# A change to a kernel

A Trainium2 kernel in raw Bass. Each change is traced through the code before it is run; then its result is given, and at the end why.

## The inputs

From the reference program:

~~~python
kernel_name = 'mk_flamingo_gated_d1_seqx_r4_bb9a1c'
~~~

The reference program's inputs, by name, type and shape:

~~~text
x: float32 [4, 1024, 256]
ctx_1024: float32 [4, 154, 256]
mask_BxS2_bk0: bool [4, 154]
g_xattn: float32 [1]
g_ffn: float32 [1]
L0_xattn_rms_scale: float32 [256]
L0_xattn_q_w: float32 [4, 256, 64]
L0_xattn_kv_w: float32 [2, 1, 256, 64]
L0_xattn_out_w: float32 [4, 64, 256]
L0_ffn_W1: float32 [1024, 256]
L0_ffn_b1: float32 [1024]
L0_ffn_W2: float32 [256, 1024]
L0_ffn_b2: float32 [256]
~~~

## The kernel

This version passes the check below. Parts that the changes do not touch are left out, as marked.

~~~python
from contextlib import ExitStack
import numpy as np
import concourse.bass as bass
from concourse import mybir
F32 = mybir.dt.float32
F32R = mybir.dt.float32r
U8 = mybir.dt.uint8
ALU = mybir.AluOpType
ACT = mybir.ActivationFunctionType
AX = mybir.AxisListType
P = 128
LN_EPS = 1e-5
# ... lines 13 to 15 left out
def flamingo_block(nc, x, ctx_main, ctx_tail, mask, gates, rms_scale, wq, wk, wv, wo, w1t, b1, w2t, b2,
                   rope_q_cos, rope_q_sin, rope_k_cos, rope_k_sin, ident, out):
    B, T, D = x.shape
    H = wo.shape[1]
    C = wo.shape[0]
    S = mask.shape[1]
    F = w1t.shape[1]
    KD = D // P
    NT = 4
    GT = NT * P
    NG = B * T // GT
    NF = F // P
    TAIL = S - P
    TP = 32
    HP = H // 2
    CT = B + 1
    assert H * TP == P and B * TP == P and 2 * C == P and NG == 2 * B and KD == 2
    x_g = x.rearrange("b (h t p) d -> (b h) p t d", h=2, t=NT)
    out_g = out.rearrange("b (h t p) d -> (b h) p t d", h=2, t=NT)
    with ExitStack() as ctx:
        def sb(name, shape, dt=F32):
            return ctx.enter_context(nc.sbuf_tensor(name, shape, dt))
        def sem(name):
            return ctx.enter_context(nc.semaphore(name))
        ident_sb = sb("ident_sb", [P, P])
# ... lines 41 to 43 left out
        gate = sb("gate", [P, 2])
# ... lines 45 to 48 left out
        scale_raw = sb("scale_raw", [P, KD])
        scale1 = sb("scale1", [P, KD])
        wq_hi = sb("wq_hi", [P, KD, H * C], F32R)
        wq_lo = sb("wq_lo", [P, KD, H * C], F32R)
        wkv_raw = sb("wkv_raw", [P, KD, 3, C])
        wkv_s = sb("wkv_s", [P, KD, 3, C])
        wo_raw = sb("wo_raw", [P, H, D])
        w_tern = [sb("w1_tern", [P, KD * F], F32R), sb("w2_tern", [P, NF * D], F32R)]
# ... lines 57 to 59 left out
        b1_sb = sb("b1_sb", [P, NF])
        b2_gated = sb("b2_gated", [P, D])
        mask_u8 = sb("mask_u8", [P, B, S], U8)
        mask_bias = sb("mask_bias", [P, B, S])
        mask_now = sb("mask_now", [P, S])
# ... lines 65 to 72 left out
        vw_hi = sb("vw_hi", [P, B, H + 1, D], F32R)
        vw_lo = sb("vw_lo", [P, B, H + 1, D], F32R)
        x_sb = [sb(f"x_sb{p}", [P, NT, D]) for p in range(2)]
        bn1 = sb("bn1", [P, NT, 6])
        mv1 = sb("mv1", [P, NT, 2])
        ve1 = sb("ve1", [P, NT])
        r1 = sb("r1", [P, NT])
        xn = sb("xn", [P, NT, D])
        xnT_hi = sb("xnT_hi", [P, KD, GT], F32R)
        xnT_lo = sb("xnT_lo", [P, KD, GT], F32R)
        q_cos = [sb(f"q_cos{j}", [P, D]) for j in range(2)]
        q_sin = [sb(f"q_sin{j}", [P, D]) for j in range(2)]
        qT_hi = [sb(f"qT_hi{j}", [P, HP, P], F32R) for j in range(2)]
        qT_lo = [sb(f"qT_lo{j}", [P, HP, P], F32R) for j in range(2)]
# ... lines 87 to 90 left out
        pT_hi = [sb(f"pT_hi{j}", [P, H + 1, P], F32R) for j in range(2)]
        pT_lo = [sb(f"pT_lo{j}", [P, H + 1, P], F32R) for j in range(2)]
# ... lines 93 to 96 left out
        x1nT_hi = sb("x1nT_hi", [P, KD, GT], F32R)
        x1nT_lo = sb("x1nT_lo", [P, KD, GT], F32R)
        prob = [sb(f"prob{t}", [P, H, S]) for t in range(NT)]
        prob_tail = sb("prob_tail", [P, NT, H, TP])
        x1_both = sb("x1_both", [P, 2 * NT * D])
        x1 = [x1_both[:, NT * D * p:NT * D * (p + 1)].rearrange("p (t d) -> p t d", t=NT) for p in range(2)]
        x1n = xn
        h_all = sb("h_all", [P, 4 * GT])
        h_act = [h_all[:, GT * j:GT * (j + 1)] for j in range(4)]
        hT_hi = sb("hT_hi", [P, NF, GT], F32R)
        hT_lo = sb("hT_lo", [P, NF, GT], F32R)
# ... lines 108 to 113 left out
        w2_raw = sb("w2_raw", [P, NF * D])
        of_x1, of_w2 = Borrow(x1_both), Borrow(w2_raw)
        of_hi = Borrow(hT_hi[:].rearrange("p c t -> p (c t)"))
        of_lo = Borrow(hT_lo[:].rearrange("p c t -> p (c t)"))
        ctx_flat = of_w2.take(CT * D)
        ctx_sb = ctx_flat.rearrange("p (t d) -> p t d", t=CT)
        ctx_nT = ctx_flat.rearrange("p (k s) -> p k s", k=KD)
        k_rot = of_w2.take(CT * P).rearrange("p (t j c) -> p t j c", t=CT, j=2)
        ctx_n = of_x1.take(CT * D).rearrange("p (t d) -> p t d", t=CT)
        b2_raw = of_x1.take(D)
        k_a, k_b = (s_neg[j][:].rearrange("p h s -> p (h s)")[:, 0:CT * C].rearrange("p (t j c) -> p t j c", t=CT, j=2)
                    for j in range(2))
        wq_s = prob[0][:].rearrange("p h s -> p (h s)")[:, 0:KD * H * C].rearrange("p (k n) -> p k n", k=KD)
        wq_raw = of_x1.take(KD * H * C).rearrange("p (k n) -> p k n", k=KD)
# ... lines 128 to 130 left out
        w_abs = of_lo.take(KD * F)
        wo_hi = of_lo.take(H * D).rearrange("p (h d) -> p h d", h=H)
        wo_lo = of_lo.take(H * D).rearrange("p (h d) -> p h d", h=H)
        w_raw = [h_all, w2_raw]
        w_low = x1_both[:, NT * D:]
        def psum(name):
            return [ctx.enter_context(nc.psum_tensor(f"{name}{j}", [P, 512], F32)) for j in range(2)]
        ps_t, ps_m, ps_s, ps_h = psum("ps_t"), psum("ps_m"), psum("ps_s"), psum("ps_h")
        ctx_in, tab_in, wkv_in, wq_in, wo_in, w_in, gate_in, mask_in, b2_in, ident_in, rope_in = (
            sem(n) for n in ("ctx_in", "tab_in", "wkv_in", "wq_in", "wo_in", "w_in", "gate_in", "mask_in",
                             "b2_in", "ident_in", "rope_in"))
        x_in = [sem("x_in0"), sem("x_in1")]
        out_done = [sem("out_done0"), sem("out_done1")]
        const_set, ctx_zeroed, zeros_set, gate_set = (
            sem(n) for n in ("const_set", "ctx_zeroed", "zeros_set", "gate_set"))
        ctx_bn_done, ctx_stats, ctx_ms_done, ctx_rstd, ctx_normed, ctxT_filled, ctxT_copied = (
            sem(n) for n in ("ctx_bn_done", "ctx_stats", "ctx_ms_done", "ctx_rstd", "ctx_normed",
                             "ctxT_filled", "ctxT_copied"))
        scale1_set, wkv_scaled, wq_scaled, wq_hi_set, wq_set, wo_hi_set, wo_set = (
            sem(n) for n in ("scale1_set", "wkv_scaled", "wq_scaled", "wq_hi_set", "wq_set", "wo_hi_set", "wo_set"))
        k_filled, k_products, k_rotated, kT_filled, kk_hi_set, kk_set = (
            sem(n) for n in ("k_filled", "k_products", "k_rotated", "kT_filled", "kk_hi_set", "kk_set"))
        v_filled, v_hi_set, v_set, v_tail_set, vw_filled, vw_hi_set, vw_set = (
            sem(n) for n in ("v_filled", "v_hi_set", "v_set", "v_tail_set", "vw_filled", "vw_hi_set", "vw_set"))
        w_summed, w_total, w_scaled, w_thr_set, w_low_set, w_set, b2_set, mask_f_set, mask_now_set = (
            sem(n) for n in ("w_summed", "w_total", "w_scaled", "w_thr_set", "w_low_set", "w_set", "b2_set",
                             "mask_f_set", "mask_now_set"))
# ... lines 158 to 191 stand in the diff
            step(1, 1, 0)
            with eng.Fori(1, B - 1, 1) as b:
                step(b * 2, 0, b)
                step(b * 2 + 1, 1, b)
            for i in range(NG - 2, NG + 2):
                step(i, i % 2, i // 2)
        VW = [(b, h) for b in range(B) for h in (0, 2, None)]
        vw_banks = [ps_h[0], ps_h[1], ps_s[0], ps_s[1]]
        def vw_slot(dst, b, h):
            if h is None:
                return dst[:, b, H, :], slice(0, D)
            return dst[:, b, h:h + 2, :].rearrange("p a d -> p (a d)"), slice(0, 2 * D)
        def kk_parts(dst, rows, col):
            main = ps_s[0][rows, :].rearrange("p (b s) -> p b s", b=B)
            tails = ps_s[1][rows, 0:P].rearrange("p (b s) -> p b s", b=B)[:, :, 0:TAIL]
            return [(dst[rows, :, col:col + P], main), (dst[rows, :, col + P:col + S], tails)]
        block = ctx.enter_context(nc.Block())
        @block.sync
        def _(sp):
            sp.dma_start(ctx_sb[:, 0:B, :], ctx_main.rearrange("b p d -> p b d")).then_inc(ctx_in, 16)
            sp.wait_ge(ctx_zeroed, 1)
            for b in range(B):
                sp.dma_start(ctx_sb[TP * b:TP * b + TAIL, B, :], ctx_tail[b]).then_inc(ctx_in, 16)
            sp.dma_start(x_sb[0][:], x_g[0]).then_inc(x_in[0], 16)
            sp.dma_start(rq_cos[:], rope_q_cos).then_inc(rope_in, 16)
            sp.dma_start(rq_sin[:], rope_q_sin).then_inc(rope_in, 16)
            sp.dma_start(x_sb[1][:], x_g[1]).then_inc(x_in[1], 16)
            sp.dma_start(b1_sb[:], b1).then_inc(w_in, 16)
            sp.dma_start(w_raw[0][:].rearrange("p (k f) -> p k f", k=KD),
                         w1t.rearrange("(k p) f -> p k f", p=P)).then_inc(w_in, 16)
            sp.wait_ge(v_filled, 2)
            sp.wait_ge(kT_filled, 2)
            sp.dma_start(w_raw[1][:].rearrange("p (k f) -> p k f", k=NF),
                         w2t.rearrange("(k p) d -> p k d", p=P)).then_inc(w_in, 16)
# ... lines 226 to 232 stand in the diff
                    sp.dma_start(x_sb[p][:], x_g[i + 2]).then_inc(x_in[p], 16)
            loop(sp, step, lambda: None)
            for p in range(2):
                sp.wait_ge(out_done[p], 16 * B)
        @block.gpsimd
        def _(pool):
# ... lines 239 to 253 left out
            def rstd(ve, r, var_sem, rstd_sem, i):
                pool.wait_ge(var_sem, i + 1)
                pool.tensor_tensor(r[:], ve[:], neghalf[:, 0:NT], ALU.pow).then_inc(rstd_sem, 1)
            rstd(ve1, r1, ln1_var, ln1_rstd, 0)
            pool.memset(prob_tail[:], 0.0).then_inc(zeros_set, 1)
# ... lines 259 to 268 left out
            def step(i, p, b):
                att, nxt, f1, _ = has(i)
                def add_b2():
                    if f1:
                        pool.wait_ge(x1n_done, i * NT)
                        if isinstance(i, int) and i == 1:
                            pool.wait_ge(b2_set, 1)
                        b2s = b2_gated[:].rearrange("p (a d) -> p a d", a=1).to_broadcast([P, NT, D])
                        pool.tensor_tensor(x1[1 - p], x1[1 - p], b2s, ALU.add).then_inc(y_base, 1)
                if not att:
# ... lines 279 to 285 stand in the diff
                    pool.wait_ge(inv_done, i * NT + (t + 1))
                    inv = p_inv[:, t, :].rearrange("p (h a) -> p h a", a=1)
                    main, tail = prob[t][:, :, 0:P], prob[t][:, :, P:S]
                    pool.tensor_tensor(main, main, inv.to_broadcast([P, H, P]), ALU.mult)
                    pool.tensor_tensor(prob_tail[:, t, :, 0:TAIL], tail, inv.to_broadcast([P, H, TAIL]),
# ... lines 291 to 305 stand in the diff
        def _(act):
            act.dma_start(ident_sb[:], ident).then_inc(ident_in, 16)
            act.dma_start(scale_raw[:], rms_scale).then_inc(wkv_in, 16)
            act.dma_start(wkv_raw[:, :, 0, :], wk.rearrange("(k p) c -> p k c", p=P)).then_inc(wkv_in, 16)
# ... lines 310 to 317 left out
            nc.scalar.activation(gate[:], gate_raw[:], ACT.Tanh).then_inc(gate_set, 1)
            act.wait_ge(wo_in, 32)
            nc.scalar.activation(wo_hi[:], wo_raw[:], ACT.Copy).then_inc(wo_hi_set, 1)
            for k in range(KD):
                act.wait_ge(ctxT_filled, k + 1)
                nc.scalar.activation(ctx_nT[:, k, 0:B * P], ps_s[k][:], ACT.Copy).then_inc(ctxT_copied, 1)
            act.wait_ge(ctxT_filled, 3)
            nc.scalar.activation(ctx_nT[:, :, B * P:], ps_h[0][:, 0:KD * P].rearrange("p (k s) -> p k s", k=KD),
                                 ACT.Copy).then_inc(ctxT_copied, 1)
            def hi_part(n, dst, src):
# ... lines 328 to 334 stand in the diff
                nc.scalar.activation(v_tmp[C:P, cols], ps[C:P], ACT.Copy).then_inc(v_hi_set, 1)
            act.wait_ge(kT_filled, 2)
            act.wait_ge(zeros_set, 3)
            for half in range(2):
                rows = slice(C * half, C * (half + 1))
                for dst, src in kk_parts(kk_hi, rows, S * half):
                    nc.scalar.activation(dst, src, ACT.Copy).then_inc(kk_hi_set, 1)
            for n, (b, h) in enumerate(VW):
                act.wait_ge(vw_filled, n + 1)
                dst, cols = vw_slot(vw_hi, b, h)
                nc.scalar.activation(dst, vw_banks[n % 4][:, cols], ACT.Copy, scale=gate[:, 0:1]).then_inc(vw_hi_set, 1)
            act.wait_ge(w_in, 16 * 3)
            for m in range(2):
                if m:
                    act.wait_ge(w_summed, m)
                nc.scalar.activation(w_abs[:], w_raw[m][:, :], ACT.Abs, accum_out=w_sums[:, m:m + 1]).then_inc(w_summed, 1)
# ... lines 351 to 357 stand in the diff
                        e = nc.scalar.activation(prob[t][:, h, :], s_neg[t % 2][:, h, :], ACT.Exp,
                                                 bias=s_min[t % 2][:, h:h + 1], scale=-1.0,
                                                 accum_out=p_sum[:, t, h:h + 1])
                    e.then_inc(exp_done, 1)
# ... lines 362 to 411 stand in the diff
            dve.wait_ge(ctx_in, 16 * (B + 1))
            for t in range(CT):
                dve.bn_stats(ctx_bn[:, t, :], ctx_sb[:, t, :]).then_inc(ctx_bn_done, 1)
# ... lines 415 to 418 left out
            def sums1(i, p, b):
                dve.wait_ge(x_in[p], b * 16 + 16)
                for t in range(NT):
                    dve.bn_stats(bn1[:, t, :], x_sb[p][:, t, :]).then_inc(bn1_done, 1)
# ... lines 423 to 428 left out
            def variances1(i):
                variances(i, bn1, mv1, ln1_stats, ve1, ln1_var, 1.0 + RMS_EPS, LN_EPS * RMS_EPS)
            def variances2(i):
                variances(i, bn2, mv2, ln2_stats, ve2, ln2_var, 1.0, LN_EPS)
            def norm1(i, p):
                dve.wait_ge(ln1_rstd, i + 1)
                for t in range(NT):
                    dve.tensor_scalar(xn[:, t, :], x_sb[p][:, t, :], mv1[:, t, 0:1], r1[:, t:t + 1],
                                      ALU.subtract, ALU.mult).then_inc(xn_done, 1)
            def lo_part(n, dst, src, hi):
                dve.wait_ge(t_hi, n + 1)
                dve.tensor_tensor(dst, src, hi, ALU.subtract).then_inc(t_lo, 1)
# ... lines 441 to 443 left out
            for k in range(KD):
# ... lines 445 to 449 left out
            sums1(0, 0, 0)
            dve.wait_ge(bn1_done, NT)
            variances1(0)
            dve.wait_ge(wq_in, 16)
            for k in range(KD):
                dve.tensor_scalar(wq_s[:, k], wq_raw[:, k], scale1[:, k:k + 1], None, ALU.mult).then_inc(wq_scaled, 1)
            dve.wait_ge(wq_scaled, KD)
# ... lines 457 to 459 left out
            norm1(0, 0)
            dve.wait_ge(k_filled, 1)
            dve.wait_ge(tab_in, 32)
            kps = ps_h[1][:, 0:CT * C].rearrange("p (t j c) -> p t j c", t=CT, j=2)
# ... lines 464 to 466 left out
                                  ALU.mult).then_inc(k_products, 1)
            dve.wait_ge(k_products, 4)
            for j in range(2):
# ... lines 470 to 476 stand in the diff
            dve.wait_ge(kk_hi_set, 4)
            for half in range(2):
                rows = slice(C * half, C * (half + 1))
                for (dst, src), (hi, _) in zip(kk_parts(kk_lo, rows, S * half), kk_parts(kk_hi, rows, S * half)):
                    dve.tensor_tensor(dst, src, hi, ALU.subtract).then_inc(kk_set, 1)
            dve.wait_ge(mask_in, 16)
            dve.tensor_scalar(mask_bias[:], mask_u8[:], MASK_FILL, -MASK_FILL, ALU.mult, ALU.add).then_inc(mask_f_set, 1)
            dve.wait_ge(gate_set, 1)
            dve.wait_ge(b2_in, 16)
            dve.tensor_scalar(b2_gated[:], b2_raw, gate[:, 1:2], None, ALU.mult).then_inc(b2_set, 1)
            for n, (b, h) in enumerate(VW):
                dve.wait_ge(vw_hi_set, n + 1)
                hi, cols = vw_slot(vw_hi, b, h)
                dve.scalar_tensor_tensor(vw_slot(vw_lo, b, h)[0], vw_banks[n % 4][:, cols], gate[:, 0:1], hi,
# ... lines 491 to 493 left out
            def ternary():
                dve.wait_ge(w_total, 1)
                dve.tensor_scalar(w_scale[:], ps_h[0][:, 0:2], 1.0 / (D * F), 1e-8, ALU.mult,
# ... lines 497 to 501 left out
                for n in range(4):
                    m, cols = n // 2, slice(n % 2 * NT * D, (n % 2 + 1) * NT * D)
# ... lines 504 to 508 left out
                    dve.scalar_tensor_tensor(w_tern[m][:, cols], w_raw[m][:, cols], w_thr[:, 0, m:m + 1], w_low,
                                             ALU.is_gt, ALU.subtract).then_inc(w_set, 1)
            def step(i, p, b):
# ... lines 512 to 520 stand in the diff
                                      q.rearrange("p (a c) -> p a c", a=2 * H), cos, ALU.mult)
                    sin = rq_sin[:, pos].rearrange("p (a j) c -> p a j c", a=1).to_broadcast([P, H, 2, C // 2])
                    dve.tensor_tensor(q_sin[t % 2][:].rearrange("p (h j c) -> p h j c", h=H, j=2)[:, :, ::-1, :],
# ... lines 524 to 531 stand in the diff
                    dve.tensor_tensor(s[:, 0, :], ps_s[0][:, 0:S], mask_now[:], ALU.add).then_inc(s_first, 1)
                    for h in range(1, H):
                        dve.tensor_tensor_reduce(
                            s[:, h, :], ps_s[h // 2][:, S * (h % 2):S * (h % 2 + 1)], mask_now[:],
                            1.0, 3.4e38, ALU.add, ALU.min, least[:, h:h + 1])
                    dve.wait_ge(s_first, i * NT + (t + 1))
                    dve.tensor_reduce(least[:, 0:1], s[:, 0, :], AX.X, ALU.min).then_inc(s_masked, 1)
                def inverse(t):
                    dve.wait_ge(exp_done, i * NT + (t + 1))
                    dve.reciprocal(p_inv[:, t, :], p_sum[:, t, :]).then_inc(inv_done, 1)
# ... lines 542 to 564 stand in the diff
                def split_h(c):
                    if not f1:
# ... lines 567 to 645 stand in the diff
        def _(pe):
            def products(dst, pairs):
                for n, (lhs, rhs) in enumerate(pairs):
                    m = pe.matmul(dst, lhs, rhs, start=(n == 0), stop=(n == len(pairs) - 1))
                return m
            def transposed_tiles(n, dst, src, k):
                if not (isinstance(n, int) and n < 2):
                    pe.wait_ge(t_lo, n - 1)
                for t in range(NT):
                    m = pe.transpose(dst[:, P * t:P * (t + 1)], src[:, t, P * k:P * (k + 1)], ident_sb[:])
                m.then_inc(t_filled, 1)
            pe.wait_ge(ident_in, 16)
            pe.wait_ge(ctx_normed, CT)
            for k in range(KD):
                for t in range(B):
                    m = pe.transpose(ps_s[k][:, P * t:P * (t + 1)], ctx_n[:, t, P * k:P * (k + 1)], ident_sb[:])
                m.then_inc(ctxT_filled, 1)
            for k in range(KD):
                m = pe.transpose(ps_h[0][:, P * k:P * (k + 1)], ctx_n[:, B, P * k:P * (k + 1)], ident_sb[:])
# ... lines 665 to 671 stand in the diff
                m = products(ps_h[1][:, C * t:C * (t + 1)],
                             [(ctx_nT[:, k, P * t:P * (t + 1)], wkv_s[:, k, 0, :]) for k in range(KD)])
            m.then_inc(k_filled, 1)
            for cols, dst in ((slice(0, B * P), ps_m[0][:]), (slice(B * P, CT * P), ps_m[1][:, 0:P])):
                products(dst, [(wkv_s[:, k, 1:3, :].rearrange("p a c -> p (a c)"), ctx_nT[:, k, cols])
                               for k in range(KD)]).then_inc(v_filled, 1)
            pe.wait_ge(k_rotated, 2)
            for t in range(CT):
                dst = ps_s[0][:, P * t:P * (t + 1)] if t < B else ps_s[1][:, 0:P]
                m = pe.transpose(dst, k_rot[:, t].rearrange("p j c -> p (j c)"), ident_sb[:])
# ... lines 682 to 699 left out
            def sum_weights():
                pe.wait_ge(w_summed, 2)
                pe.wait_ge(const_set, 2)
                pe.matmul(ps_h[0][:, 0:2], ones_sb[:], w_sums[:], start=True, stop=True).then_inc(w_total, 1)
# ... lines 704 to 718 stand in the diff
                                   for a, w in ((xnT_hi, wq_hi), (xnT_hi, wq_lo), (xnT_lo, wq_hi))]
                             ).then_inc(m_filled, 1)
# ... lines 721 to 737 stand in the diff
                        m = products(ps_s[a][:, 0:2 * S],
                                     [(qT_hi[t % 2][:, a, :], kk_hi[:, b, :]), (qT_hi[t % 2][:, a, :], kk_lo[:, b, :]),
                                      (qT_lo[t % 2][:, a, :], kk_hi[:, b, :])])
                    m.then_inc(s_filled, 1)
                def p_T(t):
# ... lines 743 to 759 stand in the diff
                                   for a, w in ((hi, vw_hi), (hi, vw_lo), (lo, vw_hi))]).then_inc(m_filled, 1)
                def x1_T():
# ... lines 762 to 773 stand in the diff
                        pe.wait_ge(h_gelu, i * NF + (c - 1 - NF))
                    w = w_tern[0][:].rearrange("p (k f) -> p k f", k=KD)
                    products(ps_h[c % 2][:], [(w[:, k, P * c:P * (c + 1)], a[:, k, :]) for k in range(KD)
                                              for a in (x1nT_hi, x1nT_lo)]).then_inc(h_filled, 1)
                def ffn_out(t):
                    if not y:
                        return
                    if t == 0:
                        pe.wait_ge(h_split, i * NF - NF)
                    w = w_tern[1][:].rearrange("p (c d) -> p c d", c=NF)
# ... lines 784 to 793 stand in the diff
                q_T(1)
                scores(0)
                q(2)
                ffn_out(2)
# ... lines 798 to 825 stand in the diff
def _rotation(positions, half):
    timescale = np.float32(MAX_WAVELENGTH) ** (np.float32(1.0 / half) * np.arange(half, dtype=np.float32))
    angle = positions.astype(np.float32)[..., None] / timescale.astype(np.float32)
    return np.cos(angle).astype(np.float32), np.sin(angle).astype(np.float32)
def kernel(x, ctx_1024, mask_BxS2_bk0, g_xattn, g_ffn, L0_xattn_rms_scale, L0_xattn_q_w, L0_xattn_kv_w,
# ... lines 831 to 835 left out
    B, T, D = x.shape
    S = memory.shape[1]
    H, _, C = q_w.shape
    p, half = np.arange(P), C // 2
    q_cos, q_sin = _rotation(S + p[:, None] + P * np.arange(T // P)[None, :], half)
# ... lines 841 to 843 left out
    tables = {
        "rope_q_cos": q_cos, "rope_q_sin": np.stack([q_sin, -q_sin], 2),
# ... lines 846 to 848 left out
    arrays = {
# ... lines 850 to 853 left out
        "rms_scale": np.asarray(L0_xattn_rms_scale).reshape(D // P, P).T,
        "wq": q_w.transpose(1, 0, 2).reshape(D, H * C),
# ... lines 856 to 863 left out
    args = {name: nc.dram_tensor(f"in_{name}", a.shape, mybir.dt.from_np(a.dtype), kind="ExternalInput").ap()
            for name, a in arrays.items()}
    out = nc.dram_tensor("out_x", x.shape, F32, kind="ExternalOutput").ap()
# ... lines 867 to 869 left out
~~~

## The check

Each version is built for the chip and then run in the instruction-level simulator with its race detector on. The run must end, and the outputs must be finite and agree with the reference within bounds. A version can fail by a data race, a semaphore race, a deadlock, NaN or inf, wrong values, a read of memory that it has not written, or a refusal by the build. The simulator fills memory that was never written with NaN and refuses most reads of bytes that still belong to an earlier tile.

## Change 1, to the kernel above

~~~diff
--- before.py
+++ after.py
@@ -158,34 +158,39 @@
         t_filled, t_hi, t_lo = sem("t_filled"), sem("t_hi"), sem("t_lo")
         m_filled, m_read = sem("m_filled"), sem("m_read")
         s_filled, s_first, s_masked = sem("s_filled"), sem("s_first"), sem("s_masked")
-        h_filled, h_gelu, h_hi, h_split = sem("h_filled"), sem("h_gelu"), sem("h_hi"), sem("h_split")
+        h_filled, h_gelu, h_split = sem("h_filled"), sem("h_gelu"), sem("h_split")
         bn1_done, ln1_stats, ln1_var, ln1_rstd, xn_done = (
             sem(n) for n in ("bn1_done", "ln1_stats", "ln1_var", "ln1_rstd", "xn_done"))
         bn2_done, ln2_stats, ln2_var, ln2_rstd, x1n_done = (
             sem(n) for n in ("bn2_done", "ln2_stats", "ln2_var", "ln2_rstd", "x1n_done"))
         q_roped, exp_done, inv_done, prob_done, y_base = (
             sem(n) for n in ("q_roped", "exp_done", "inv_done", "prob_done", "y_base"))
-        T_SLOT = {"x1n": 0, "q": 2, "p": 6, "xn": 14}
-        def t_use(i, kind, k=0):
-            if isinstance(i, int) and i == NG:
-                return 16 * i - 2 + k
-            return i * 16 + (T_SLOT[kind] + k)
-        def t_bank(kind, k=0):
-            return ps_t[(T_SLOT[kind] + k) % 2]
-        M_SLOT = {"q": (0, 1, 4, 6), "y": (2, 3, 5, 7), "att": (8, 9, 10, 11)}
-        def m_use(i, kind, t):
-            if isinstance(i, int) and i < 2:
-                return 8 * i + {"q": 0, "att": 4}[kind] + t
-            if isinstance(i, int) and i >= NG:
-                return 12 * NG - 8 + 4 * (i - NG) + t
-            return i * 12 + (M_SLOT[kind][t] - 8)
-        def m_bank(i, kind, t):
-            alone = isinstance(i, int) and (i < 2 or i >= NG)
-            return ps_m[(t if alone else M_SLOT[kind][t]) % 2]
         def has(i):
             if not isinstance(i, int):
                 return True, True, True, True
             return i < NG, i + 1 < NG, 1 <= i <= NG, i >= 2
+        T_ORDER = ("q0", "q1", "q2", "x1n0", "x1n1", "q3", "p0", "tail0", "p1", "tail1", "xn0", "xn1",
+                   "p2", "tail2", "p3", "tail3")
+        M_ORDER = ("q0", "q1", "y0", "y1", "q2", "y2", "q3", "y3", "att0", "att1", "att2", "att3")
+        def present(order, i):
+            att, nxt, f1, y = has(i)
+            stage = {"q": att, "p": att, "tail": att, "att": att, "xn": nxt, "x1n": f1, "y": y}
+            return [u for u in order if stage[u[:-1]]]
+        def use(order, first, i, what):
+            if isinstance(i, int):
+                return first + sum(len(present(order, j)) for j in range(i)) + present(order, i).index(what)
+            ahead = use(order, first, 2, what) - 2 * len(order)
+            return i * len(order) + ahead
+        def t_use(i, what):
+            return use(T_ORDER, KD, i, what)
+        def m_use(i, what):
+            return use(M_ORDER, 0, i, what)
+        def bank(banks, uses, i, what):
+            return banks[uses(i if isinstance(i, int) else 2, what) % 2]
+        def t_bank(i, what):
+            return bank(ps_t, t_use, i, what)
+        def m_bank(i, what):
+            return bank(ps_m, m_use, i, what)
         def loop(eng, step, between):
             step(0, 0, 0)
             between()
@@ -226,7 +231,7 @@
             def step(i, p, b):
                 att, _, _, y = has(i)
                 if y:
-                    sp.wait_ge(m_read, m_use(i, "y", NT - 1) + 1)
+                    sp.wait_ge(m_read, m_use(i, f"y{NT - 1}") + 1)
                     sp.dma_start(out_g[i - 2], x1[p][:]).then_inc(out_done[p], 16)
                 if att and not (isinstance(i, int) and i + 2 >= NG):
                     sp.wait_ge(bn2_done, i * NT + NT)
@@ -279,7 +284,7 @@
                     add_b2()
                     return
                 def rope_add(t):
-                    pool.wait_ge(m_read, m_use(i, "q", t) + 1)
+                    pool.wait_ge(m_read, m_use(i, f"q{t}") + 1)
                     q = q_cos[t % 2]
                     pool.tensor_tensor(q[:], q[:], q_sin[t % 2][:], ALU.add).then_inc(q_roped, 1)
                 def normalise(t):
@@ -291,15 +296,15 @@
                                        ALU.mult).then_inc(prob_done, 1)
                 rope_add(0)
                 rope_add(1)
+                if nxt:
+                    rstd(ve1, r1, ln1_var, ln1_rstd, i + 1)
                 rope_add(2)
                 normalise(0)
                 rope_add(3)
-                add_b2()
                 normalise(1)
                 normalise(2)
-                if nxt:
-                    rstd(ve1, r1, ln1_var, ln1_rstd, i + 1)
                 normalise(3)
+                add_b2()
                 rstd(ve2, r2, ln2_var, ln2_rstd, i)
             loop(pool, step, lambda: None)
         @block.scalar
@@ -328,7 +333,7 @@
                 act.wait_ge(t_filled, n + 1)
                 nc.scalar.activation(dst, src, ACT.Copy).then_inc(t_hi, 1)
             for k in range(KD):
-                hi_part(k, xnT_hi[:, k, :], t_bank("xn", k)[:])
+                hi_part(k, xnT_hi[:, k, :], ps_t[k][:])
             for n, (cols, ps) in enumerate(((slice(0, B * P), ps_m[0][:]), (slice(B * P, CT * P), ps_m[1][:, 0:P]))):
                 act.wait_ge(v_filled, n + 1)
                 nc.scalar.activation(v_T[0:C, cols], ps[0:C], ACT.Copy).then_inc(v_hi_set, 1)
@@ -351,7 +356,7 @@
             def step(i, p, b):
                 att, nxt, f1, _ = has(i)
                 def q_hi(t):
-                    hi_part(t_use(i, "q", t), qT_hi[t % 2][:].rearrange("p a b -> p (a b)"), t_bank("q", t)[:, 0:D])
+                    hi_part(t_use(i, f"q{t}"), qT_hi[t % 2][:].rearrange("p a b -> p (a b)"), t_bank(i, f"q{t}")[:, 0:D])
                 def exps(t):
                     act.wait_ge(s_masked, i * NT + (t + 1))
                     for h in range(H):
@@ -362,50 +367,55 @@
                 def p_hi(t):
                     if t < 2:
                         if not (isinstance(i, int) and i == 0):
-                            act.wait_ge(m_filled, m_use(i - 1, "att", t + 2) + 1)
+                            act.wait_ge(m_filled, m_use(i - 1, f"att{t + 2}") + 1)
                     else:
-                        act.wait_ge(m_filled, m_use(i, "att", t - 2) + 1)
-                    hi_part(t_use(i, "p", 2 * t), pT_hi[t % 2][:, 0:H, :].rearrange("p h s -> p (h s)"),
-                            t_bank("p", 2 * t)[:])
-                    hi_part(t_use(i, "p", 2 * t + 1), pT_hi[t % 2][:, H, :], t_bank("p", 2 * t + 1)[:, 0:P])
+                        act.wait_ge(m_filled, m_use(i, f"att{t - 2}") + 1)
+                    hi_part(t_use(i, f"p{t}"), pT_hi[t % 2][:, 0:H, :].rearrange("p h s -> p (h s)"),
+                            t_bank(i, f"p{t}")[:])
+                    hi_part(t_use(i, f"tail{t}"), pT_hi[t % 2][:, H, :], t_bank(i, f"tail{t}")[:, 0:P])
                 def gelu(c):
                     if not f1:
                         return
                     act.wait_ge(h_filled, i * NF + (c + 1 - NF))
                     if not (isinstance(i, int) and i == 1 and c < 4):
                         act.wait_ge(h_split, i * NF + (c - 3 - NF))
-                    nc.scalar.activation(h_act[c % 4][:], ps_h[c % 2][:], ACT.Gelu,
-                                         bias=b1_sb[:, c:c + 1]).then_inc(h_gelu, 1)
-                if f1:
-                    for k in range(KD):
-                        hi_part(t_use(i, "x1n", k), x1nT_hi[:, k, :], t_bank("x1n", k)[:])
+                    for dst in (h_act[c % 4][:], hT_hi[:, c, :]):
+                        g = nc.scalar.activation(dst, ps_h[c % 2][:], ACT.Gelu, bias=b1_sb[:, c:c + 1])
+                    g.then_inc(h_gelu, 1)
+                def x1n_hi():
+                    if f1:
+                        for k in range(KD):
+                            hi_part(t_use(i, f"x1n{k}"), x1nT_hi[:, k, :], t_bank(i, f"x1n{k}")[:])
+                def xn_hi():
+                    if nxt:
+                        for k in range(KD):
+                            hi_part(t_use(i, f"xn{k}"), xnT_hi[:, k, :], t_bank(i, f"xn{k}")[:])
                 if att:
                     q_hi(0)
                     q_hi(1)
                     exps(0)
                     q_hi(2)
                     exps(1)
+                x1n_hi()
+                if att:
+                    exps(2)
                     q_hi(3)
-                    exps(2)
                     p_hi(0)
-                    exps(3)
                 gelu(0)
                 if att:
+                    exps(3)
                     p_hi(1)
+                xn_hi()
                 gelu(1)
+                gelu(2)
                 if att:
                     p_hi(2)
-                gelu(2)
+                gelu(3)
+                gelu(4)
                 if att:
                     p_hi(3)
-                gelu(3)
-                gelu(4)
-                gelu(5)
-                if nxt:
-                    for k in range(KD):
-                        hi_part(t_use(i, "xn", k), xnT_hi[:, k, :], t_bank("xn", k)[:])
-                gelu(6)
-                gelu(7)
+                for c in range(5, NF):
+                    gelu(c)
             loop(act, step, lambda: None)
         @block.vector
         def _(dve):
@@ -470,7 +480,7 @@
                 dve.tensor_tensor(k_rot[:, :, j, :], k_a[:].rearrange("p t j c -> p t (j c)"),
                                   k_b[:].rearrange("p t j c -> p t (j c)"), ALU.add).then_inc(k_rotated, 1)
             for k in range(KD):
-                lo_part(k, xnT_lo[:, k, :], t_bank("xn", k)[:], xnT_hi[:, k, :])
+                lo_part(k, xnT_lo[:, k, :], ps_t[k][:], xnT_hi[:, k, :])
             for n, (cols, ps) in enumerate(((slice(0, B * P), ps_m[0][:]), (slice(B * P, CT * P), ps_m[1][:, 0:P]))):
                 dve.wait_ge(v_hi_set, 2 * n + 2)
                 dve.tensor_tensor(v_T[C:P, cols], ps[C:P], v_tmp[C:P, cols], ALU.subtract).then_inc(v_set, 1)
@@ -512,9 +522,9 @@
                 att, nxt, f1, y = has(i)
                 first = isinstance(i, int) and i == 0
                 def rope(t):
-                    n = m_use(i, "q", t)
+                    n = m_use(i, f"q{t}")
                     dve.wait_ge(m_filled, n + 1)
-                    q = m_bank(i, "q", t)[:, 0:D]
+                    q = m_bank(i, f"q{t}")[:, 0:D]
                     pos = NT * p + t
                     cos = rq_cos[:, pos, :].rearrange("p (a c) -> p a c", a=1).to_broadcast([P, 2 * H, C // 2])
                     dve.tensor_tensor(q_cos[t % 2][:].rearrange("p (a c) -> p a c", a=2 * H),
@@ -524,8 +534,8 @@
                                       q.rearrange("p (h j c) -> p h j c", h=H, j=2), sin,
                                       ALU.mult).then_inc(m_read, 1)
                 def q_lo(t):
-                    lo_part(t_use(i, "q", t), qT_lo[t % 2][:].rearrange("p a b -> p (a b)"),
-                            t_bank("q", t)[:, 0:D], qT_hi[t % 2][:].rearrange("p a b -> p (a b)"))
+                    lo_part(t_use(i, f"q{t}"), qT_lo[t % 2][:].rearrange("p a b -> p (a b)"),
+                            t_bank(i, f"q{t}")[:, 0:D], qT_hi[t % 2][:].rearrange("p a b -> p (a b)"))
                 def mask_and_min(t):
                     dve.wait_ge(s_filled, i * NT + (t + 1))
                     s, least = s_neg[t % 2], s_min[t % 2]
@@ -542,23 +552,23 @@
                 def ffn_out(t):
                     if not y:
                         return
-                    n = m_use(i, "y", t)
+                    n = m_use(i, f"y{t}")
                     dve.wait_ge(m_filled, n + 1)
                     dve.wait_ge(y_base, i - 1)
                     ys = x1[p][:, t, :]
-                    dve.scalar_tensor_tensor(ys, m_bank(i, "y", t)[:, 0:D], gate[:, 1:2], ys,
+                    dve.scalar_tensor_tensor(ys, m_bank(i, f"y{t}")[:, 0:D], gate[:, 1:2], ys,
                                              ALU.mult, ALU.add).then_inc(m_read, 1)
                 def p_lo(t):
-                    lo_part(t_use(i, "p", 2 * t), pT_lo[t % 2][:, 0:H, :].rearrange("p h s -> p (h s)"),
-                            t_bank("p", 2 * t)[:], pT_hi[t % 2][:, 0:H, :].rearrange("p h s -> p (h s)"))
-                    lo_part(t_use(i, "p", 2 * t + 1), pT_lo[t % 2][:, H, :], t_bank("p", 2 * t + 1)[:, 0:P],
+                    lo_part(t_use(i, f"p{t}"), pT_lo[t % 2][:, 0:H, :].rearrange("p h s -> p (h s)"),
+                            t_bank(i, f"p{t}")[:], pT_hi[t % 2][:, 0:H, :].rearrange("p h s -> p (h s)"))
+                    lo_part(t_use(i, f"tail{t}"), pT_lo[t % 2][:, H, :], t_bank(i, f"tail{t}")[:, 0:P],
                             pT_hi[t % 2][:, H, :])
                 def residual(t):
-                    n = m_use(i, "att", t)
+                    n = m_use(i, f"att{t}")
                     dve.wait_ge(m_filled, n + 1)
                     if t == 0 and not (isinstance(i, int) and i < 2):
                         dve.wait_ge(out_done[p], b * 16)
-                    dve.tensor_tensor(x1[p][:, t, :], m_bank(i, "att", t)[:, 0:D], x_sb[p][:, t, :],
+                    dve.tensor_tensor(x1[p][:, t, :], m_bank(i, f"att{t}")[:, 0:D], x_sb[p][:, t, :],
                                       ALU.add).then_inc(m_read, 1)
                     dve.wait_ge(m_read, n + 1)
                     dve.bn_stats(bn2[:, t, :], x1[p][:, t, :]).then_inc(bn2_done, 1)
@@ -567,79 +577,80 @@
                         return
                     g = i * NF + (c + 1 - NF)
                     dve.wait_ge(h_gelu, g)
-                    dve.tensor_copy(hT_hi[:, c, :], h_act[c % 4][:]).then_inc(h_hi, 1)
-                    dve.wait_ge(h_hi, g)
                     dve.tensor_tensor(hT_lo[:, c, :], h_act[c % 4][:], hT_hi[:, c, :], ALU.subtract).then_inc(h_split, 1)
-                if att:
-                    if p == 0:
-                        dve.tensor_copy(mask_now[:], mask_bias[:, b, :]).then_inc(mask_now_set, 1)
-                    rope(0)
-                    rope(1)
-                if f1:
-                    for k in range(KD):
-                        lo_part(t_use(i, "x1n", k), x1nT_lo[:, k, :], t_bank("x1n", k)[:], x1nT_hi[:, k, :])
-                ffn_out(0)
-                if att:
-                    q_lo(0)
-                    if p == 0:
-                        dve.wait_ge(mask_now_set, b + 1)
-                ffn_out(1)
-                if att:
-                    q_lo(1)
-                    mask_and_min(0)
-                    rope(2)
-                ffn_out(2)
-                if att:
-                    q_lo(2)
-                    mask_and_min(1)
-                    inverse(0)
-                    rope(3)
-                ffn_out(3)
-                if att:
-                    q_lo(3)
-                    mask_and_min(2)
-                    inverse(1)
-                    mask_and_min(3)
-                    inverse(2)
-                if nxt:
-                    sums1(i + 1, 1 - p, b if p == 0 else b + 1)
-                    dve.wait_ge(bn1_done, i * NT + 2 * NT)
-                if att:
-                    p_lo(0)
+                def x1n_lo():
+                    if f1:
+                        for k in range(KD):
+                            lo_part(t_use(i, f"x1n{k}"), x1nT_lo[:, k, :], t_bank(i, f"x1n{k}")[:], x1nT_hi[:, k, :])
+                def xn_lo():
                     if nxt:
-                        variances1(i + 1)
-                    inverse(3)
-                split_h(0)
-                if att:
-                    residual(0)
-                    p_lo(1)
-                if nxt:
-                    norm1(i + 1, 1 - p)
-                split_h(1)
-                if att:
-                    residual(1)
-                    p_lo(2)
-                split_h(2)
-                if att:
-                    residual(2)
-                    p_lo(3)
-                split_h(3)
-                split_h(4)
-                if att:
-                    residual(3)
-                    dve.wait_ge(bn2_done, i * NT + NT)
-                split_h(5)
-                if att:
-                    variances2(i)
-                if nxt:
-                    for k in range(KD):
-                        lo_part(t_use(i, "xn", k), xnT_lo[:, k, :], t_bank("xn", k)[:], xnT_hi[:, k, :])
-                split_h(6)
-                if att:
+                        for k in range(KD):
+                            lo_part(t_use(i, f"xn{k}"), xnT_lo[:, k, :], t_bank(i, f"xn{k}")[:], xnT_hi[:, k, :])
+                def norm2():
                     dve.wait_ge(ln2_rstd, i + 1)
                     for t in range(NT):
                         dve.tensor_scalar(x1n[:, t, :], x1[p][:, t, :], mv2[:, t, 0:1], r2[:, t:t + 1],
                                           ALU.subtract, ALU.mult).then_inc(x1n_done, 1)
+                if not att:
+                    for t in range(NT - 1):
+                        ffn_out(t)
+                    x1n_lo()
+                    ffn_out(NT - 1)
+                    for c in range(NF):
+                        split_h(c)
+                    return
+                if p == 0:
+                    dve.tensor_copy(mask_now[:], mask_bias[:, b, :]).then_inc(mask_now_set, 1)
+                rope(0)
+                rope(1)
+                if nxt:
+                    sums1(i + 1, 1 - p, b if p == 0 else b + 1)
+                ffn_out(0)
+                if nxt:
+                    dve.wait_ge(bn1_done, i * NT + 2 * NT)
+                q_lo(0)
+                if nxt:
+                    variances1(i + 1)
+                ffn_out(1)
+                q_lo(1)
+                if p == 0:
+                    dve.wait_ge(mask_now_set, b + 1)
+                mask_and_min(0)
+                rope(2)
+                ffn_out(2)
+                q_lo(2)
+                mask_and_min(1)
+                inverse(0)
+                rope(3)
+                x1n_lo()
+                mask_and_min(2)
+                inverse(1)
+                ffn_out(3)
+                q_lo(3)
+                if nxt:
+                    norm1(i + 1, 1 - p)
+                p_lo(0)
+                mask_and_min(3)
+                inverse(2)
+                residual(0)
+                inverse(3)
+                p_lo(1)
+                xn_lo()
+                residual(1)
+                split_h(0)
+                split_h(1)
+                p_lo(2)
+                split_h(2)
+                residual(2)
+                split_h(3)
+                p_lo(3)
+                split_h(4)
+                residual(3)
+                dve.wait_ge(bn2_done, i * NT + NT)
+                split_h(5)
+                variances2(i)
+                split_h(6)
+                norm2()
                 split_h(7)
             loop(dve, step, ternary)
         @block.tensor
@@ -665,7 +676,7 @@
             m.then_inc(ctxT_filled, 1)
             pe.wait_ge(xn_done, NT)
             for k in range(KD):
-                transposed_tiles(k, t_bank("xn", k), xn, k)
+                transposed_tiles(k, ps_t[k], xn, k)
             pe.wait_ge(wkv_scaled, KD)
             pe.wait_ge(ctxT_copied, 3)
             for t in range(CT):
@@ -704,15 +715,16 @@
             def step(i, p, b):
                 att, nxt, f1, y = has(i)
                 def bank_m(kind, t):
-                    n = m_use(i, kind, t)
+                    n = m_use(i, f"{kind}{t}")
                     if not (isinstance(n, int) and n < 2):
                         pe.wait_ge(m_read, n - 1)
-                    return m_bank(i, kind, t)[:, 0:D]
+                    return m_bank(i, f"{kind}{t}")[:, 0:D]
                 def q(t):
                     if not att:
                         return
                     if t == 0:
-                        pe.wait_ge(t_lo, xn_ready)
+                        ready = KD if isinstance(i, int) and i == 0 else t_use(i - 1, "xn1") + 1
+                        pe.wait_ge(t_lo, ready)
                     tile = slice(P * t, P * (t + 1))
                     dst = bank_m("q", t)
                     products(dst, [(a[:, k, tile], w[:, k, :]) for k in range(KD)
@@ -721,17 +733,17 @@
                 def q_T(t):
                     if not att:
                         return
-                    n = t_use(i, "q", t)
+                    n = t_use(i, f"q{t}")
                     pe.wait_ge(t_lo, n - 1)
                     pe.wait_ge(q_roped, i * NT + (t + 1))
                     for a in range(HP):
-                        m = pe.transpose(t_bank("q", t)[:, P * a:P * (a + 1)], q_cos[t % 2][:, P * a:P * (a + 1)],
+                        m = pe.transpose(t_bank(i, f"q{t}")[:, P * a:P * (a + 1)], q_cos[t % 2][:, P * a:P * (a + 1)],
                                          ident_sb[:])
                     m.then_inc(t_filled, 1)
                 def scores(t):
                     if not att:
                         return
-                    pe.wait_ge(t_lo, t_use(i, "q", t) + 1)
+                    pe.wait_ge(t_lo, t_use(i, f"q{t}") + 1)
                     if not (isinstance(i, int) and i == 0 and t == 0):
                         pe.wait_ge(s_masked, i * NT + t)
                     for a in range(HP):
@@ -743,17 +755,17 @@
                     if not att:
                         return
                     pe.wait_ge(prob_done, i * NT + (t + 1))
-                    n = t_use(i, "p", 2 * t)
+                    n = t_use(i, f"p{t}")
                     pe.wait_ge(t_lo, n - 1)
                     for h in range(H):
-                        m = pe.transpose(t_bank("p", 2 * t)[:, P * h:P * (h + 1)], prob[t][:, h, 0:P], ident_sb[:])
+                        m = pe.transpose(t_bank(i, f"p{t}")[:, P * h:P * (h + 1)], prob[t][:, h, 0:P], ident_sb[:])
                     m.then_inc(t_filled, 1)
                     pe.wait_ge(t_lo, n)
-                    pe.transpose(t_bank("p", 2 * t + 1)[:, 0:P], prob_tail[:, t].rearrange("p h s -> p (h s)"), ident_sb[:]).then_inc(t_filled, 1)
+                    pe.transpose(t_bank(i, f"tail{t}")[:, 0:P], prob_tail[:, t].rearrange("p h s -> p (h s)"), ident_sb[:]).then_inc(t_filled, 1)
                 def attend(t):
                     if not att:
                         return
-                    pe.wait_ge(t_lo, t_use(i, "p", 2 * t + 1) + 1)
+                    pe.wait_ge(t_lo, t_use(i, f"tail{t}") + 1)
                     dst = bank_m("att", t)
                     hi, lo = pT_hi[t % 2], pT_lo[t % 2]
                     products(dst, [(a[:, c, :], w[:, b, c, :]) for c in range(H + 1)
@@ -762,12 +774,12 @@
                     if f1:
                         pe.wait_ge(x1n_done, i * NT)
                         for k in range(KD):
-                            transposed_tiles(t_use(i, "x1n", k), t_bank("x1n", k), x1n, k)
+                            transposed_tiles(t_use(i, f"x1n{k}"), t_bank(i, f"x1n{k}"), x1n, k)
                 def ffn_in(c):
                     if not f1:
                         return
                     if c == 0:
-                        pe.wait_ge(t_lo, t_use(i, "x1n", 1) + 1)
+                        pe.wait_ge(t_lo, t_use(i, "x1n1") + 1)
                         if isinstance(i, int) and i == 1:
                             pe.wait_ge(w_set, 4)
                     if not (isinstance(i, int) and i == 1 and c < 2):
@@ -784,10 +796,13 @@
                     dst = bank_m("y", t)
                     products(dst, [(a[:, c, P * t:P * (t + 1)], w[:, c, :]) for c in range(NF)
                                    for a in (hT_hi, hT_lo)]).then_inc(m_filled, 1)
-                xn_ready = 2 if isinstance(i, int) and i == 0 else i * 16
+                def xn_T():
+                    if nxt:
+                        pe.wait_ge(xn_done, i * NT + 2 * NT)
+                        for k in range(KD):
+                            transposed_tiles(t_use(i, f"xn{k}"), t_bank(i, f"xn{k}"), xn, k)
                 q(0)
                 q(1)
-                x1_T()
                 ffn_out(0)
                 q_T(0)
                 ffn_out(1)
@@ -798,28 +813,26 @@
                 q_T(2)
                 scores(1)
                 q(3)
+                x1_T()
+                scores(2)
                 ffn_out(3)
                 q_T(3)
-                scores(2)
-                scores(3)
                 p_T(0)
                 ffn_in(0)
+                scores(3)
+                ffn_in(1)
                 attend(0)
                 p_T(1)
-                ffn_in(1)
+                xn_T()
                 attend(1)
+                ffn_in(2)
                 p_T(2)
-                ffn_in(2)
+                ffn_in(3)
                 attend(2)
+                ffn_in(4)
                 p_T(3)
-                ffn_in(3)
-                ffn_in(4)
+                ffn_in(5)
                 attend(3)
-                ffn_in(5)
-                if nxt:
-                    pe.wait_ge(xn_done, i * NT + 2 * NT)
-                    for k in range(KD):
-                        transposed_tiles(t_use(i, "xn", k), t_bank("xn", k), xn, k)
                 ffn_in(6)
                 ffn_in(7)
             loop(pe, step, sum_weights)
~~~

### Trace

1. Hunks in order.
- Semaphores and index helpers: `h_hi` dropped. `T_SLOT`/`M_SLOT` become `T_ORDER`/`M_ORDER`, with `use`, `t_use`, `m_use`, `bank` (ps_t, ps_m).
- SP: `m_use(i, f"y{NT - 1}")`.
- Pool: `rstd(ve1…)` moves up, after `rope_add(1)`; `add_b2` moves down, after `normalise(3)`.
- ACT: setup uses `ps_t[k]`; `gelu` is issued twice, to `h_act` and `hT_hi`; x1n_hi and xn_hi are moved.
- DVE: the copy into `hT_hi` and its wait go; the step is reordered, with a separate path for `not att`.
- PE: x1_T moves later and xn_T earlier; scores and ffn_in are interleaved differently; `ready` replaces `xn_ready`.

2. Numbering, NG = 8. T uses: setup takes 0 and 1. Step 0 has no x1n, so 14 uses, 2..15. Step 1 has 16, 16..31. Step 2 begins at 32, so the symbolic form is `i * 16 + index`. Step 7 has no xn: 112..125. Step 8 has x1n at 126, 127. M uses: steps 0 and 1 have 8 each, step 2 begins at 16, so symbolic is `i * 12 - 8 + index`; step 8 begins at 88, y only. At symbolic i = 2, `m_use(i - 1, "att2")` = 12 - 8 + 10 = 14; the integer form for step 1 is 8 + 6 = 14. `t_use(i - 1, "xn1")` at symbolic i = 2 is 16 + 11 = 27, equal to 16 + 11. Strides 16 and 12 are even, so a bank picked at i = 2 holds for all trips. Numbering agrees everywhere.

3. Do all engines follow the same order? PE transposes: q0 q1 q2, x1n, q3, p0/tail0, p1/tail1, xn, p2/tail2, p3/tail3. ACT hi: q0 q1 q2 x1n q3 p0 p1 xn p2 p3. DVE lo: the same. PE matmuls: q0 q1 y0 y1 q2 y2 q3 y3 att0..3; DVE reads: rope0 rope1 ffn0 ffn1 rope2 ffn2 rope3 ffn3 residual0..3. Step 8 on PE: y0 y1 y2, x1_T, y3; DVE: three ffn_out, x1n_lo, ffn_out(3). They match, so each count names the intended tile.

4. Can the first half of a middle step deadlock? DVE: rope0, rope1, sums1. `x_in` for group i+1 was loaded by SP in step i-1 after `bn2_done` of that step, so it does not depend on step i. `ffn_out(0)` needs `y_base >= i - 1`, from Pool's step i-1 `add_b2`, which needs `x1n_done >= (i-1)*NT`, earlier still. q_lo(0) needs q_T(0) and rope_add(0); then variances1 releases Pool's `rstd`, before rope_add(2). PE q2 waits ffn0, y2 waits ffn1, q3 waits rope2. x1n1 waits t_lo through q2, and q_lo(2) precedes mask_and_min(1). scores(2) waits mask 1. Pool's normalise(0) waits inverse(0), which precedes rope(3); rope_add(3) follows. All are reached.

5. Second half. q_T(3) waits x1n0's lo, tail0 waits q3's lo; DVE does both before p_lo(0). q_hi(3) follows exps(2), whose mask precedes q_lo(3). norm1 needs Pool's early rstd. scores(3) needs mask 2 and q_lo(3), and DVE reaches mask 3 after p_lo(0). gelu(0) needs only ffn_in(0), so exps(3) and inverse(3) follow. p_T(1) waits p_lo(0); xn0 and xn1 wait p_lo(1), which follows residual(0), fed by attend(0), issued before p_T(1). attend(1) follows xn_T and needs p_lo(1).

6. Tail of the step. ffn_in(2) waits gelu(0), ffn_in(3) gelu(1). p_hi(2) stands after gelu(2), whose ffn_in(2) precedes p_T(2). p_hi(3) stands after gelu(4), which needs ffn_in(4), before p_T(3), and one split. DVE has split 0 before p_lo(2). attend(3) needs residual(1). gelu(7) needs split 4, before norm2. norm2 waits Pool's rstd2, after add_b2, which waits only last step's norm2 and, at i = 1, `b2_set` from setup. No cycle remains.

7. `x1n = xn`: can norm1(i+1) overwrite it while x1_T reads? norm1 comes after `x1n_lo`, whose `dve.wait_ge(t_hi, n + 1)` follows ACT's t_filled wait, so both transposes are done. norm2 comes after `xn_lo`, which likewise follows xn_T. In the other direction, xn_T waits `xn_done >= i*NT + 2*NT`, the count after norm1(i+1), and x1_T waits `x1n_done >= i*NT`. `xnT_hi` is overwritten only after t_filled of xn, later on PE than q(3); the Trainium skill's TensorE page states that matmuls complete in program order. Ordered.

8. The new ACT write to `hT_hi[:, c, :]`. PE readers are ffn_out(0..3) of step i, all before ffn_in(0), whose h_filled gelu(0) awaits. DVE's former read is split_h(c) of step i-1: gelu waits `h_split >= i*NF + (c - 3 - NF)`; at i = 2, c = 0 that is 5, and split 0 is count 1. The same wait guards h_act, last read by split c-4. At i = 1 with c < 4 there is no h_split wait, but ffn_in(0) waits `w_set, 4`, after the setup work on DVE; the borrowers of `of_hi` are in left-out lines and no claim is made beyond that chain.

9. Does one `h_gelu` increment cover both activations? It sits on the second, and the ACT queue is strict FIFO as the Trainium skill's PSUM page says. The same form serves exps, where one exp_done covers H activations. Thus DVE reads both `h_act` and `hT_hi` complete, and PE does not reuse ps_h before both reads. The removed `h_hi` wait guarded DVE's own copy, which is gone. ACT already writes F32R tiles such as `xnT_hi`, and may read PSUM. Both evaluations take the same inputs, so `h_act - hT_hi` remains the rounding remainder.

10. Other reuse. s_neg[0] is rewritten by mask 2 after inverse(0) waited exp_done; s_neg[1] by mask 3 after inverse(1); the next step's masks follow inverse(2) and inverse(3). q_cos[0] is rewritten by rope(2) after q_lo(0), q_cos[1] by rope(3) after q_lo(1). qT_hi[0] by q_hi(2) follows q_T(2), behind scores(0) on PE; qT_hi[1] by q_hi(3) follows scores(1). pT_hi keeps its att waits. mask_now is written at p == 0, and `mask_now_set` is awaited before mask 0.

11. `x1`: the late add_b2 touches x1[1 - p], while DVE and SP in step i use x1[p]. The next step's ffn_out waits y_base; its output DMA waits m_read after those adds. residual(0) still waits out_done. r1 and ve1: DVE's norm1(i) waited the prior rstd before variances1(i+1) rewrites ve1, and Pool rewrites r1 only after ln1_var, which comes after norm1(i)'s reads in DVE order. Nothing is open.

12. Weighing: the reordered queues agree on every count, no wait cycle appears, and the moved buffers stay guarded. The riskiest new access is ACT's write of `hT_hi`, closed by `act.wait_ge(h_filled, …)` with the h_split wait. The remaining doubt lies in left-out setup lines. The forecast is a pass.

Verdict before the run: it passes the check (chance of passing: 88 in 100).

### Result

The version passed the check.

## Why change 1 passed

A near version deadlocked:

~~~text
DeadlockException: Deadlock detected!
simulate(): machine quiescent with 41 timeline(s) still parked — deadlock:
  core 0 I-1097: parked on SemWait { wait: SyncWait { sync_type: semaphore, id: 155, ant_name: Some("t_filled"), wait_mode: sem_ge_imm, wait_value: Some(127), wait_reg: None }, receive_overhead_ns: 8 }
  core 0 I-131: parked on SemWait { wait: SyncWait { sync_type: semaphore, id: 159, ant_name: Some("m_read"), wait_mode: sem_ge_imm, wait_value: Some(92), wait_reg: None }, receive_overhead_ns: 0 }
[cut]
~~~

From that version to this one:

~~~diff
--- before.py
+++ after.py
@@ -593,7 +593,8 @@
                                           ALU.subtract, ALU.mult).then_inc(x1n_done, 1)
                 if not att:
+                    for t in range(NT - 1):
+                        ffn_out(t)
                     x1n_lo()
-                    for t in range(NT):
-                        ffn_out(t)
+                    ffn_out(NT - 1)
                     for c in range(NF):
                         split_h(c)
~~~

The rule comes from the code: with two `ps_m` banks, PE fills M use n only after `pe.wait_ge(m_read, n - 1)`. In step 8 the y uses are 88 to 91, and PE issues y0, y1, y2, then `x1_T`, then y3. Uses 88 and 89 need `m_read` 87 and 88, which step 7's att3 (use 87) supplies. Use 90 needs 89, so DVE must have read y0 before PE can reach `x1_T`.

The passing lines do this: `for t in range(NT - 1): ffn_out(t)` stands before `x1n_lo()`. Moving y3 behind it is harmless, since PE issues y3 after the transposes.

The near version put `x1n_lo()` first. DVE then waits `t_hi` 127 (T use 126, x1n0) before reading y0. ACT waits for `t_filled` 127, as I-1097 shows. PE is likely parked at y2 on `m_read` 89, in front of the transposes that would raise `t_filled`. SP's wait for 92, in I-131, is `m_use(8, "y3") + 1`, a consequence. The DVE and PE entries are likely, since the message is cut.

In the middle steps the same order holds: DVE runs `ffn_out(0)` to `ffn_out(2)` and `rope(3)` before `x1n_lo()`, and PE runs `q(3)` before `x1_T()`.

On a chip. No chip run of this version is shown, and a pass in the simulator leaves that open.

The trace in hindsight. The forecast was right. Step 3 decided it by setting the step 8 orders of PE and DVE side by side, but it concluded only that counts name the right tile; it never ran the wait for `m_read` 89, and the deadlock steps traced middle steps.

Step 5, "gelu(0) needs only ffn_in(0)": for i of 2 or more it also waits `h_split` at (i-1)*NF - 3, met in the previous step. Step 6, "gelu(7) needs split 4": the wait is for count 4, so `split_h(3)`. Neither changes the verdict.

Step 8 left the users of `of_hi` to unprinted lines; the result settles that setup for the simulator.

To carry over. When a transpose or its consumer is moved between queues that share two-bank rotations, run the shortened last steps by hand too, and check that the consumer frees each bank the producer needs before it waits for what the producer issues later.
